# A change to a kernel

A Trainium2 kernel in raw Bass. Each change is traced through the code before it is run; then its result is given, and at the end why.

## The inputs

From the reference program:

~~~python
kernel_name = 'mk_hybrid_d1_jaxref_r8_7645d6'
~~~

The reference program's inputs, by name, type and shape:

~~~text
L0_attn_a_x: float32 [8, 256, 128]
L0_attn_a_Wq: float32 [128, 128]
L0_attn_a_Wk: float32 [128, 128]
L0_attn_a_Wv: float32 [128, 128]
L0_attn_a_Wo: float32 [128, 128]
L0_attn_b_qkv_w: float32 [384, 128]
L0_attn_b_qkv_b: float32 [384]
L0_attn_b_proj_w: float32 [128, 128]
L0_attn_b_proj_b: float32 [128]
L0_ffn_router_w: float32 [64, 128]
L0_ffn_e_bias: float32 [64]
L0_ffn_Wg: float32 [64, 128, 64]
L0_ffn_Wu: float32 [64, 128, 64]
L0_ffn_Wd: float32 [64, 64, 128]
L0_ffn_SWg: float32 [128, 128]
L0_ffn_SWu: float32 [128, 128]
L0_ffn_SWd: float32 [128, 128]
~~~

## The kernel

This version passes the check below. Parts that the changes do not touch are left out, as marked.

~~~python
from contextlib import ExitStack
import concourse.bass as bass
from concourse import mybir
F32 = mybir.dt.float32
F32R = mybir.dt.float32r
ALU = mybir.AluOpType
ACT = mybir.ActivationFunctionType
AX_X = mybir.AxisListType.X
P = 128
B, N = 8, 256
T = B * N
TILES = T // P
H, HD = 16, 8
E, I = 64, 64
PAIRS = E // 2
GROUPS = 4
GT = T // GROUPS
GTILES = GT // P
LT = 2 * GTILES
# ... lines 20 to 30 left out
FF_TOK = 512
FF_STEPS = T // FF_TOK
FF_PAIR = 2 * FF_TOK
FF_PAIRS = (PAIRS + 1) * FF_STEPS // 2
SCALE_B = HD ** -0.5
AHEAD = UNITS + 5
CR_GRP, CR_SCR = 2, 16
CR_WS, CR_HL, CR_H, CR_YD = 1, 2, 5, 5
ROUTE_SCALE = 2.5
C_ID, C_HS, C_ROT, C_COS, C_SIN, C_END = 0, 128, 144, 272, 784, 1296
class Steps:
    def __init__(self, eng, sem):
        self.eng, self.sem, self.n = eng, sem, 0
    def do(self, ins):
        ins.then_inc(self.sem, 1)
        self.n += 1
    def sync(self):
        self.eng.wait_ge(self.sem, self.n)
def hybrid(nc, x, consts, wA, wB, bqk, brow, rwT, wexp, out):
    ctx = ExitStack()
    def sem(name):
        return ctx.enter_context(nc.semaphore(name))
    c_d = nc.dram_tensor("routing_coefficients", [E, T], F32, kind="Internal").ap()
    with ctx:
# ... lines 55 to 61 left out
        eb_s = keep("eb_s", [P, E])
        rw_s = keep("rw_s", [P, E])
# ... lines 64 to 76 left out
        def bank(n, k=1):
            return ps[:, 512 * n:512 * (n + k)]
        with ExitStack() as att:
            def sb(name, shape, dt=F32):
                return att.enter_context(nc.sbuf_tensor(name, shape, dt))
            qt = sb("qt", [P, CHUNKS, T], F32R)
            kt = sb("kt", [P, CHUNKS, T], F32R)
# ... lines 84 to 119 left out
        with ExitStack() as late:
# ... lines 121 to 156 left out
                b_otok = [sb_(f"b_otok{g}", [P, 4, P]) for g in range(2)]
                b_oT = [sb_(f"b_oT{g}", [P, 4 * P]) for g in range(2)]
            with ExitStack() as ffn:
                def sb(name, shape, dt=F32):
                    return ffn.enter_context(nc.sbuf_tensor(name, shape, dt))
                xh = sb("xh", [P, T], F32R)
                xl = sb("xl", [P, T], F32R)
                wraw = [sb(f"wraw{s}", [P, 3 * P]) for s in range(2)]
# ... lines 165 to 176 stand in the diff
                    perm = sr("perm", [P, 2, P])
                    halves = sr("halves", [P, H])
                    f_xn = [sr(f"f_xn{g}", [P, GTILES, P]) for g in range(GROUPS)]
                    f_xT = [sr(f"f_xT{g}", [P, GT]) for g in range(GROUPS)]
                    f_off = [sr(f"f_off{g}", [P, GTILES]) for g in range(GROUPS)]
                    sc = two("sc", [P, LT, E])
                    sfc = sr("sfc", [P, LT, E])
                    top = [sr(f"top{k}", [P, LT * 8, w]) for k, w in enumerate((4, 2, 1))]
                    second = [sr(f"second{k}", [P, LT * 8, w]) for k, w in enumerate((4, 2, 1))]
                    lesser = [sr(f"lesser{k}", [P, LT * 8, w]) for k, w in enumerate((2, 1))]
                    gs = sr("gs", [P, LT, 12])
                    g8 = sr("g8", [P, LT, 8])
                    gr = sr("gr", [P, LT, 12])
                    gm = sr("gm", [P, LT, 8])
                    mk = sr("mk", [P, LT, E])
                    k8 = sr("k8", [P, LT, 8])
                    mr = sr("mr", [P, LT, E])
# ... lines 194 to 202 stand in the diff
                yT = sb("yT", [P, T])
        s_x = [sem(f"x_group_loaded{g}") for g in range(GROUPS)]
        s_id = sem("identity_loaded")
        s_wa = sem("a_weights_loaded")
        s_in = sem("late_inputs_loaded")
        s_bin = sem("b_inputs_loaded")
        s_out = sem("output_stored")
        s_phase = sem("phase_done")
# ... lines 211 to 214 left out
        s_wn = sem("natural_weights_ready")
# ... lines 216 to 257 left out
        s_natc = sem("rope_tables_ready")
# ... lines 259 to 271 left out
        s_bpv = sem("b_pv_in_psum")
        s_bev = sem("b_pv_copied")
        s_fstat = sem("f_stats_ready")
        s_fstd = sem("f_std_ready")
        s_foff = sem("f_offsets_ready")
        s_boff = sem("b_offsets_ready")
        s_fxn = sem("f_xn_ready")
# ... lines 279 to 284 stand in the diff
        s_cf = sem("coef_ready")
        s_cT = sem("coefT_in_psum")
        s_cst = [sem(f"coef_stored{g}") for g in range(2)]
        s_wl = [sem(f"expert_weights_loaded{s}") for s in range(2)]
        s_ws = sem("expert_weights_split")
        s_z = sem("zero_ready")
        s_g = sem("gate_in_psum")
        s_u_ = sem("up_in_psum")
        s_cl = [sem(f"expert_coefs_loaded{s}") for s in range(4)]
        s_sg = sem("silu_ready")
        s_h1 = sem("gate_up_ready")
# ... lines 296 to 306 left out
        def meet(eng, n):
            eng.sem_inc(s_phase, 1)
            eng.wait_ge(s_phase, 5 * n)
        def lap(f, i, g):
            return GROUPS * f + 2 * i + g + 1
        def group(i, g, width=GT):
            return bass.ds(i * (2 * width) + g * width, width)
        def tok(s, m=0, n=N):
            return slice(s * N + m, s * N + m + n)
        def side(g):
            return 3 * (g % 2)
        def gtok(g):
            return slice(g * GT, (g + 1) * GT)
        @block.sync
        def _(sp):
            x_tiles = x.rearrange("b (m p) d -> p (b m) d", p=P)
            def load_x(g):
                tiles = slice(g * GTILES, (g + 1) * GTILES)
                sp.dma_start(X[:, tiles, :], x_tiles[:, tiles, :]).then_inc(s_x[g], 16)
            load_x(0)
            sp.dma_start(cst[:, :], consts[:, C_ID:C_ID + P]).then_inc(s_id, 16)
            sp.dma_start(wa[:, :], wA).then_inc(s_wa, 16)
            for g in range(1, GROUPS):
                load_x(g)
            sp.dma_start(wo_b[:, :], wB[:, 3 * P:4 * P]).then_inc(s_in, 16)
            sp.dma_start(pb_s[:, :], brow[0:1, P:2 * P].broadcast_to([P, P])).then_inc(s_in, 16)
            sp.dma_start(eb_s[:, :], brow[0:1, 2 * P:2 * P + E].broadcast_to([P, E])).then_inc(s_in, 16)
            sp.dma_start(rw_s[:, :], rwT).then_inc(s_in, 16)
            def experts_phase(f):
                base = (PAIRS + 1) * f
# ... lines 337 to 345 stand in the diff
                            sp.dma_start(cbc[s][e * I:(e + 1) * I, :],
                                         row.rearrange("a n -> (a n)").partition_broadcast(I)).then_inc(s_cl[s], 16)
            def store_coefs(f):
                for i in range(GROUPS // 2):
                    for g in range(2):
                        sp.wait_ge(s_ch, lap(f, i, g) + CR_GRP)
# ... lines 352 to 364 stand in the diff
            sp.dma_start(wv_b[:, :], wB[:, 2 * P:3 * P]).then_inc(s_bin, 16)
# ... lines 366 to 378 stand in the diff
            experts_phase(1)
            out_tiles = out.rearrange("b (m p) d -> p (b m) d", p=P)
            for c in range(FF_STEPS):
# ... lines 382 to 387 stand in the diff
            def mm(o, l, r, start=True, stop=True, **kw):
                return pe.matmul(o, l, r, start=start, stop=stop, **kw)
            def rows(j):
                return slice(32 * j, 32 * (j + 1))
            def xn_transposed_a(g):
                pe.wait_ge(s_xn, g + 1)
                if g >= 1:
# ... lines 395 to 398 left out
            def project_a(g):
                if g == 0:
                    pe.wait_ge(s_wn, 2)
# ... lines 402 to 405 left out
                mm(bank(1), wn[:, 0:P], xT[g % 2][:, :])
                mm(bank(2), wn[:, P:2 * P], xT[g % 2][:, :]).then_inc(s_qk, 1)
            def values_a(g):
                if g >= 1:
                    pe.wait_ge(s_tab, g)
                for t in range(GTILES):
                    last = mm(bank(3 - side(g))[:, t * P:(t + 1) * P], xT[g % 2][:, t * P:(t + 1) * P],
                              wa[:, 2 * P:3 * P])
                last.then_inc(s_v, 1)
            def norms_a(g):
# ... lines 416 to 418 left out
                for k, sq in enumerate((sqq, sqk)):
                    for t in range(GTILES):
                        col = (k * GTILES + t) * H
                        last = mm(bank(side(g))[:, col:col + H], sq[:, t * P:(t + 1) * P], heads[:, :])
                last.then_inc(s_nrm, 1)
            def select_half(half, steps):
                for n, (table, src) in enumerate(steps):
                    for c in (2 * half, 2 * half + 1):
                        last = mm(bank(4 + c), table[rows(c), :, :].rearrange("p j r -> p (j r)"), src[rows(c), :],
# ... lines 428 to 457 left out
            def select_gk(g):
                pe.wait_ge(s_outL, 4 * g + 2)
                for v in range(4):
                    if v == 2:
                        pe.wait_ge(s_outR, 3 * g + 2)
                    last = mm(bank(4 + v), gks[:, v * P:(v + 1) * P], tabT[1][:, :])
                    if v % 2 == 1:
                        last.then_inc((s_selL, s_selR)[v // 2], 1)
            def select_gq(g):
                pe.wait_ge(s_outL, 4 * g + 3)
                mm(bank(4), gqs[:, :], tabT[0][:, :]).then_inc(s_selL, 1)
# ... lines 469 to 488 left out
            def diff(U):
# ... lines 490 to 492 left out
                for mt in range(MT):
                    for i in range(2):
                        last = mm(bank(i)[:, mt * N:(mt + 1) * N], kt[rows(j0 + i), c, tok(s, mt * P, P)],
                                  qt[rows(j0 + i), c, tok(s)], tile_position=(32 * (j0 + i), 0))
                last.then_inc(s_D, 1)
            def recip(U):
# ... lines 499 to 501 left out
                for mt in range(MT):
                    for i in range(2):
                        last = mm(bank(2 + i)[:, mt * N:(mt + 1) * N], gk[rows(j0 + i), c, tok(s, mt * P, P)],
                                  gq[rows(j0 + i), tok(s)], tile_position=(32 * (j0 + i), 0))
                last.then_inc(s_G, 1)
            def pv(v, s, c, w, out, keys=range(MT)):
                for mt in keys:
                    for j in range(4):
                        h = 4 * c + j
                        col = (j * MT + mt) * N
                        last = mm(out[rows(j), :],
# ... lines 513 to 534 left out
            def o_projected(s):
                pe.wait_ge(s_oTs, s + 1)
                for m in range(MT):
                    last = mm(bank(7)[:, m * P:(m + 1) * P], oT[:, m * P:(m + 1) * P], wa[:, 3 * P:4 * P])
# ... lines 539 to 566 left out
            def rope_tables():
                pe.wait_ge(s_perm, 1)
                pe.wait_ge(s_xh, lap(0, 1, 0))
                mm(bank(0), perm[:, 0, :], rope_in[:, 0:GT])
                mm(bank(2), perm[:, 0, :], rope_in[:, GT:2 * GT])
                for r in range(2):
                    last = mm(bank(4)[:, 2 * r:2 * r + 2], perm[:, r, :], bqk_s[:, :])
# ... lines 574 to 581 left out
            def project_b(g):
# ... lines 583 to 585 left out
                mm(bank(1), w2[:, 0, 0, :], b_xT[g % 2][:, :])
                mm(bank(2), w2[:, 0, 1, :], b_xT[g % 2][:, :]).then_inc(s_p1, 1)
                if g >= 1:
                    pe.wait_ge(s_u, 2 * g)
                mm(bank(3), w2[:, 1, 0, :], b_xT[g % 2][:, :])
                mm(bank(0), w2[:, 1, 1, :], b_xT[g % 2][:, :]).then_inc(s_p2, 1)
            def values_b(g):
                pe.wait_ge(s_u, 2 * g + 1)
                for t in range(GTILES):
                    last = mm(bank(1)[:, t * P:(t + 1) * P], b_xT[g % 2][:, t * P:(t + 1) * P], wv_b[:, :])
# ... lines 596 to 624 left out
            def b_score_step(U, nt, i):
                s, c, j0 = U // UNITS, U % UNITS // 2, 2 * (U % 2)
                return mm(bank(i)[:, nt * N:(nt + 1) * N], b_qt[rows(j0 + i), c, tok(s, nt * P, P)],
                          b_kt[rows(j0 + i), c, tok(s)], tile_position=(32 * (j0 + i), 0))
            def b_shifted_step(U, mt, i):
                s, c, j0 = U // UNITS, U % UNITS // 2, 2 * (U % 2)
                return mm(bank(2 + 2 * (U % 2) + i)[:, mt * N:(mt + 1) * N], b_kt[rows(j0 + i), c, tok(s, mt * P, P)],
# ... lines 632 to 663 left out
            def b_max_selected(s, half):
# ... lines 665 to 668 left out
                for c in range(2):
                    last = mm(bank(7)[:, c * N:(c + 1) * N], mxs[:, 2 * half + c, :], mxT[:, :])
# ... lines 671 to 696 left out
            def o_of_b():
# ... lines 698 to 707 left out
                def projected(c):
# ... lines 709 to 715 left out
                    for j in range(4):
                        last = mm(bank(4 * (c % 2) + 3)[:, j * P:(j + 1) * P], b_oT[c % 2][:, j * P:(j + 1) * P],
# ... lines 718 to 726 left out
            def spare(i, g):
                return 4 * i + 2 * g
            def f_transposed(f, i, g):
                pe.wait_ge(s_fxn, lap(f, i, g))
                for j in range(GTILES):
                    last = pe.transpose(bank(spare(i, g))[:, j * P:(j + 1) * P], f_xn[2 * i + g][:, j, :], ident)
                last.then_inc(s_fxnT, 1)
            def logits(f, i, g):
                pe.wait_ge(s_fxT, lap(f, i, g))
                for j in range(GTILES):
                    last = mm(bank(spare(i, g) + 1)[:, j * E:(j + 1) * E], f_xT[2 * i + g][:, j * P:(j + 1) * P],
                              rw_s[:, :])
                last.then_inc(s_lg, 1)
            def coefs_transposed(f, i):
# ... lines 741 to 749 stand in the diff
                else:
                    for g in range(2):
                        f_transposed(f, 0, g)
                    for g in range(2):
                        logits(f, 0, g)
                for g in range(2):
                    f_transposed(f, 1, g)
                if f == 0:
                    pe.wait_ge(s_ores, B)
                for g in range(2):
                    logits(f, 1, g)
# ... lines 761 to 773 stand in the diff
                p0 = FF_PAIRS * f
                def y(m, slot, side):
                    pe.wait_ge(s_hl, m + (1 + CR_HL))
                    ring = 2 * (slot % 2) + side
                    for k in range(2):
                        cols = slice(k * FF_TOK, (k + 1) * FF_TOK)
                        hi, lo = hh[ring][:, cols], hl[ring][:, cols]
                        for l, rhs in ((whi[slot], hi), (whi[slot], lo), (wlo[slot], hi)):
# ... lines 782 to 800 stand in the diff
                        for side in range(2):
                            for c in (2 * side, 2 * side + 1):
                                gate_up(i * (4 * FF_STEPS) + (s0 + (s + 1) * FF_STEPS + c), s, c, False)
                            y(i * 8 + (p0 + 2 * s + side), (s - 1) % 4, side)
                for side in range(2):
                    y(p0 + FF_PAIRS - 2 + side, 3, side)
                for c in range(FF_STEPS):
                    pe.wait_ge(s_yT, FF_STEPS * f + c + 1)
# ... lines 809 to 811 left out
                    last.then_inc(s_yP, 1)
                pe.wait_ge(s_yP, FF_STEPS * (f + 1))
            pe.sem_inc(s_yd, CR_YD)
            pe.wait_ge(s_id, 16)
            pe.wait_ge(s_wa, 16)
            prepare_a()
            meet(pe, 1)
# ... lines 819 to 825 stand in the diff
            samples_b()
            o_of_b()
# ... lines 828 to 834 stand in the diff
            st = Steps(act, s_act)
            def norm_std(stage, g):
                act.wait_ge(s_stat, GROUPS * stage + g + 1)
                act.activation(std[g][:, :], mv[g][:, :, 1], ACT.Sqrt, bias=eps_s[:, 0:1]).then_inc(s_std, 1)
            def xT_a(g):
                act.wait_ge(s_xnT, g + 1)
                act.activation(xT[g % 2][:, :], bank(side(g)), ACT.Copy).then_inc(s_xT, 1)
# ... lines 842 to 847 left out
            def highs_a(g):
                act.activation(qh[g % 2][:, :], bank(1), ACT.Copy)
                act.activation(kh[g % 2][:, :], bank(2), ACT.Copy).then_inc(s_hi, 1)
            def values_a(g):
# ... lines 852 to 854 left out
                act.activation(vt[:, g * GTILES:(g + 1) * GTILES, 0:H * VH]
                               .rearrange("p t (h c) -> p t h c", c=VH)[:, :, :, 0:HD],
                               bank(3 - side(g)).rearrange("p (t h d) -> p t h d", t=GTILES, d=HD), ACT.Copy
                               ).then_inc(s_vc, 1)
            def select_a(g, more):
# ... lines 860 to 863 left out
                act.activation(tabT[0][:, :], bank(4), ACT.Copy).then_inc(s_tq, 1)
# ... lines 865 to 875 left out
                act.activation(gk[:, 0:2, gtok(g)], left, ACT.Copy).then_inc(s_outL, 1)
                act.wait_ge(s_selL, 4 * g + 4)
                act.activation(gq[:, gtok(g)], bank(4), ACT.Copy).then_inc(s_outL, 1)
# ... lines 879 to 889 left out
            def samples_a():
                def logs(C, scale, bias, power):
                    w = rr[:, C % RR, :]
                    act.wait_ge(s_S, C + 1)
                    if bias is None:
                        st.do(act.activation(w, w, ACT.Ln))
                    else:
                        st.do(act.activation(w, w, ACT.Ln, scale=scale, bias=bias))
# ... lines 898 to 917 left out
            def rope_tables():
                act.wait_ge(s_nat, 1)
                act.wait_ge(s_sgn, 1)
                act.activation(cos_s[:, :], bank(0), ACT.Copy)
                act.activation(sin_s[:, :], bank(2), ACT.Copy, scale=sgn[:, 0:1])
                act.activation(b2[:, :, :], bank(4)[:, 0:4].rearrange("p (r k) -> p r k", k=2), ACT.Copy
                               ).then_inc(s_natc, 1)
# ... lines 925 to 932 left out
            def xT_b(g):
                act.wait_ge(s_xnT, GROUPS + g + 1)
                act.activation(b_xT[g % 2][:, :], bank(2), ACT.Copy).then_inc(s_xT, 1)
            def highs_b(g):
                for k, hi in enumerate((b_qh, b_kh)):
                    act.wait_ge(s_rope, 2 * g + k + 1)
                    last = act.activation(hi[g % 2][:, :], rope[k][:, :], ACT.Copy)
                last.then_inc(s_hi, 1)
            def select_q_b(g):
                act.wait_ge(s_selL, 4 * GROUPS + 2 * g + 1)
                act.activation(b_qt[:, 0:2, gtok(g)], bank(4, 2).rearrange("p (c n) -> p c n", c=2), ACT.Copy
# ... lines 944 to 948 left out
            def prepare_b():
                norm_std(1, 0)
                act.wait_ge(s_phase, 5 * 3)
# ... lines 952 to 966 left out
            def samples_b():
                def copy_out(n):
                    s, c = n // 2, n % 2 * 2
                    act.wait_ge(s_bpv, 2 * (n + 1))
                    act.activation(o_all[:, c:c + 2, tok(s)], bank(6).rearrange("p (c n) -> p c n", c=2), ACT.Copy
# ... lines 972 to 982 left out
            def o_of_b():
                for c in range(CHUNKS):
                    act.wait_ge(s_oT, B + c + 1)
                    act.activation(b_oT[c % 2][:, :], bank(4 * (c % 2) + 2), ACT.Copy).then_inc(s_oTs, 1)
            def spare(i, g):
                return 4 * i + 2 * g
# ... lines 989 to 998 left out
            def f_norm_copy(f, i):
                for g in range(2):
                    act.wait_ge(s_fxnT, lap(f, i, g))
                    act.activation(f_xT[2 * i + g][:, :], bank(spare(i, g)), ACT.Copy).then_inc(s_fxT, 1)
                    act.activation(xh[:, group(i, g)], bank(spare(i, g)), ACT.Copy).then_inc(s_xh, 1)
            def scores(f, i):
                for g in range(2):
                    act.wait_ge(s_lg, lap(f, i, g))
                    act.activation(sc[i][:, g * GTILES:(g + 1) * GTILES, :].rearrange("p t e -> p (t e)"),
                                   bank(spare(i, g) + 1)[:, 0:GTILES * E], ACT.Sigmoid).then_inc(s_sc, 1)
            def coef_copies(f, i):
# ... lines 1010 to 1016 stand in the diff
                    f_norm_std(f, 3)
                    act.wait_ge(s_fxn, 2)
                    f_norm_apply(f, 1)
                    act.wait_ge(s_xh, 2)
                    f_norm_copy(f, 1)
                else:
                    for g in range(GROUPS):
                        f_norm_std(f, g)
                    f_norm_apply(f, 0)
                    f_norm_copy(f, 0)
                    f_norm_apply(f, 1)
                    scores(f, 0)
                    f_norm_copy(f, 1)
                scores(f, 1)
# ... lines 1031 to 1051 stand in the diff
                    for s in range(4):
                        for c in range(FF_STEPS):
                            n = i * (4 * FF_STEPS) + (s0 + (s + 1) * FF_STEPS + c)
                            silu(n, c, n - 1)
                            if c % 2 == 0:
                                side = c // 2
                                high(i * 8 + (p0 + 2 * s + side + 1), (2 * (s % 2) + side + 3) % 4)
                end = p0 + FF_PAIRS
                high(end - 1, 3)
                for c in range(FF_STEPS):
                    act.wait_ge(s_yd, end - 1 + c // 2 + CR_YD)
                    act.activation(yT[:, c * FF_TOK:(c + 1) * FF_TOK], bank(c), ACT.Copy).then_inc(s_yT, 1)
                act.wait_ge(s_yT, FF_STEPS * (f + 1))
            act.sem_inc(s_ch, CR_GRP)
            prepare_a()
            act.wait_ge(s_outL, 4 * GROUPS)
            meet(act, 1)
# ... lines 1069 to 1075 stand in the diff
            samples_b()
            o_of_b()
            act.wait_ge(s_oTs, B + CHUNKS)
# ... lines 1079 to 1085 stand in the diff
            def natural(w):
                return w.rearrange("p (u g d) -> p g d u", g=2, d=HD)
            def stacked(w):
                return w.rearrange("p (g d u) -> p g d u", g=2, d=HD)
            def selectors():
                pool.memset(sel[:, :, :, :].rearrange("p s j r -> p (s j r)").bitcast(F32), 0.0)
                pool.memset(nsel[:, :, :, :].rearrange("p s j r -> p (s j r)").bitcast(F32), 0.0)
                pool.memset(gks[:, :].bitcast(F32), 0.0).then_inc(s_pool, 1)
# ... lines 1094 to 1120 left out
            def prepare_a():
                pool.memset(one_c[:, :], 1.0)
                pool.wait_ge(s_wa, 16)
                pool.tensor_copy(natural(wn[:, 0:P]), stacked(wa[:, 0:P])).then_inc(s_wn, 1)
                pool.tensor_scalar(natural(wn[:, P:2 * P]), stacked(wa[:, P:2 * P]), -2.0, None, ALU.mult
                                   ).then_inc(s_wn, 1)
# ... lines 1127 to 1132 left out
            def rope_weights():
# ... lines 1134 to 1147 left out
                last.then_inc(s_wn, 1)
                pool.wait_ge(s_wn, 3)
# ... lines 1150 to 1168 left out
                                   ).then_inc(s_pbx, 1)
            def split(raw, slot, n, loaded):
                pool.wait_ge(s_wl[raw], loaded)
                pool.sem_inc(s_mark, 1)
                pool.tensor_copy(whi[slot][:, :], wraw[raw][:, :]).then_inc(s_whi, 1)
                pool.wait_ge(s_whi, n)
                pool.tensor_tensor(wlo[slot][:, :], wraw[raw][:, :], whi[slot][:, :],
                                   ALU.subtract).then_inc(s_ws, 1)
# ... lines 1177 to 1183 stand in the diff
                        split(s % 2, s, i * 4 + (w0 + 2 + s), i * 32 + 16 * (loads[s % 2] + s // 2 + 1))
# ... lines 1185 to 1191 stand in the diff
            pool.wait_ge(s_sel, 2)
            meet(pool, 1)
            samples_a()
            pool.wait_ge(s_S, CHUNKS * B)
# ... lines 1196 to 1202 stand in the diff
            samples_b()
            pool.wait_ge(s_pbx, 1)
# ... lines 1205 to 1211 stand in the diff
            st = Steps(dve, s_dve)
            def norm_stats(stage, g, done):
                for j in range(GTILES):
                    st.do(dve.bn_stats(stats[g % GROUPS][:, j, :], X[:, g * GTILES + j, :]))
                st.sync()
                for j in range(GTILES):
                    last = dve.bn_aggr(mv[g][:, j, :], stats[g][:, j, :])
                last.then_inc(done, 1)
            def norm_scale(stage, g):
                dve.wait_ge(s_std, GROUPS * stage + g + 1)
                st.do(dve.reciprocal(rstd[g][:, :], std[g][:, :]))
            def norm_apply(g, to, done):
                for j in range(GTILES):
                    last = dve.tensor_scalar(to[:, j, :], X[:, g * GTILES + j, :], mv[g][:, j, 0:1],
                                             rstd[g][:, j:j + 1], ALU.subtract, ALU.mult)
                last.then_inc(done, 1)
            def blocks():
# ... lines 1229 to 1232 left out
                st.do(dve.tensor_reduce(an[:, 0:4], ones[:, 24:28, :], AX_X, ALU.add))
# ... lines 1234 to 1236 left out
            def lows_a(g):
                dve.wait_ge(s_hi, g + 1)
                dve.tensor_tensor(ql[g % 2][:, :], bank(1), qh[g % 2][:, :], ALU.subtract)
                dve.tensor_tensor(kl[g % 2][:, :], bank(2), kh[g % 2][:, :], ALU.subtract).then_inc(s_lo, 1)
            def tables_a(g):
                cols = 2 * GTILES * H
                nrm = bank(side(g))[:, 0:cols]
# ... lines 1244 to 1247 left out
                st.do(dve.tensor_scalar(an[:, :], nrm, -1.0, 1.0, ALU.mult, ALU.add))
                st.do(dve.tensor_copy(tb[:, :, 6], nrm))
                st.sync()
                st.do(dve.tensor_tensor(tb[:, :, 7], nrm, tb[:, :, 6], ALU.subtract))
                st.do(dve.scalar_tensor_tensor(an_abs[:, :], an[:, :], -1.0, an[:, :], ALU.mult, ALU.max))
                st.do(dve.tensor_scalar(an_cls[:, :, 0], an[:, :], 0.0, None, ALU.is_gt))
                st.do(dve.tensor_scalar(an_cls[:, :, 1], an[:, :], 0.0, None, ALU.is_le))
                st.sync()
                st.do(dve.reciprocal(an_rec[:, :], an_abs[:, :]))
                dve.tensor_copy(tb[:, :, 4:6], an_cls[:, :, :])
                st.sync()
                st.do(dve.tensor_scalar(an_hl[:, :, 0], an_rec[:, :], A_MOST, None, ALU.min))
                st.sync()
                st.do(dve.scalar_tensor_tensor(an_hl[:, :, 1], an_rec[:, :], A_MOST, an_hl[:, :, 0],
                                               ALU.min, ALU.subtract))
                st.sync()
                dve.tensor_tensor(tb[:, :, 0:4].rearrange("p n (c e) -> p n c e", e=2),
                                  an_cls[:, :, :].unsqueeze(3).broadcast_to([P, cols, 2, 2]),
                                  an_hl[:, :, :].unsqueeze(2).broadcast_to([P, cols, 2, 2]),
# ... lines 1267 to 1302 left out
            def step(*instructions):
                st.do(instructions[-1])
                st.sync()
            def tiles(op):
                for j in range(LT):
# ... lines 1308 to 1310 left out
            def route_bests(f, i):
                dve.wait_ge(s_sc, lap(f, i, 1))
                step(dve.tensor_tensor(sfc[:, :, :], sc[i][:, :, :],
                                       eb_s[:, :].unsqueeze(1).broadcast_to([P, LT, E]), ALU.add))
# ... lines 1315 to 1330 left out
            def route_experts(f, i):
                step(dve.tensor_tensor(mk[:, :, :].rearrange("p t (g e) -> p (t g) e", e=8), by_group,
                                       gm[:, :, :].rearrange("p t g -> p (t g)").unsqueeze(2)
                                       .broadcast_to([P, LT * 8, 8]), ALU.mult))
# ... lines 1335 to 1341 left out
                if i == 1:
                    dve.wait_ge(s_cT, lap(f, 0, 1))
                dve.scalar_tensor_tensor(coef[:, :, :], wsel[:, :, :], ROUTE_SCALE,
                                         wrec[:, :].unsqueeze(2).broadcast_to([P, LT, E]),
                                         ALU.mult, ALU.mult).then_inc(s_cf, 1)
            def marks():
                st.do(dve.memset(gs[:, :, 8:12], BIG))
# ... lines 1349 to 1356 stand in the diff
                st.sync()
                dve.scalar_tensor_tensor(f_off[g][:, :], mv[g][:, :, 0], -1.0, rstd[g][:, :],
                                         ALU.mult, ALU.mult).then_inc(s_foff, 1)
            def f_apply_here(g):
                norm_apply(g, f_xn[g], s_fxn)
            def f_copies_here(g):
                dve.wait_ge(s_fxnT, g + 1)
                dve.tensor_copy(f_xT[g][:, :], bank(2 * g)).then_inc(s_fxT, 1)
# ... lines 1365 to 1371 stand in the diff
                st.sync()
                st.do(dve.tensor_reduce(sgn[:, :], halves[:, :], AX_X, ALU.add))
                st.sync()
                dve.tensor_scalar(sgn[:, :], sgn[:, :], -2.0, 1.0, ALU.mult, ALU.add).then_inc(s_sgn, 1)
            def prepare_f(f):
                if f == 1:
                    marks()
# ... lines 1379 to 1393 left out
            def samples_a():
                def clamp(U):
# ... lines 1396 to 1399 left out
                    at = slice(U % 2 * UC, (U % 2 + 1) * UC)
                    dve.tensor_scalar(xr[:, C % XR, at], bank(0, 2), 0.0, None, ALU.max).then_inc(s_N, 1)
                def ratio(U):
                    C = U // 2
                    at = slice(U % 2 * UC, (U % 2 + 1) * UC)
# ... lines 1405 to 1419 left out
                def normalise(s):
                    dve.wait_ge(s_oP, s + 1)
                    raw = bank(6, 2).rearrange("p (m h x) -> p m h x", m=MT, x=32)
                    st.do(dve.reciprocal(rden[:, :, :], raw[:, :, :, HD]))
# ... lines 1424 to 1481 left out
            def prepare_b():
# ... lines 1483 to 1500 left out
                def lows_b(g):
                    dve.wait_ge(s_hi, GROUPS + g + 1)
                    for lo, hi, k in ((b_ql, b_qh, 0), (b_kl, b_kh, 1)):
                        last = dve.tensor_tensor(lo[g % 2][:, :], rope[k][:, :], hi[g % 2][:, :], ALU.subtract)
# ... lines 1505 to 1513 left out
                dve.wait_ge(s_phase, 5 * 3)
# ... lines 1515 to 1524 left out
            def samples_b():
# ... lines 1526 to 1531 left out
                def max_split(s):
# ... lines 1533 to 1538 left out
                    st.do(dve.tensor_scalar(rows[:, :, :, :, 0], whole, -1.0, None, ALU.mult))
                    st.sync()
                    for t in range(MT):
                        last = dve.scalar_tensor_tensor(rows[:, t, :, :, 1], whole[:, t], -1.0, rows[:, t, :, :, 0],
                                                        ALU.mult, ALU.subtract)
# ... lines 1544 to 1549 left out
                def shift(s, half):
# ... lines 1551 to 1553 left out
                    cs = slice(2 * half, 2 * half + 2)
# ... lines 1555 to 1569 left out
            def o_of_b():
                def normalise(c, half):
# ... lines 1572 to 1575 left out
                    st.do(dve.reciprocal(den, raw[:, :, :, HD]))
# ... lines 1577 to 1594 left out
            def experts(f):
                s0 = (PAIRS + 1) * FF_STEPS * f
                p0 = FF_PAIRS * f
                def gate_up(n, m, c):
                    if c % 2 == 0:
                        dve.wait_ge(s_hl, m + (CR_HL - 1))
                    dve.wait_ge(s_sg, n + 1)
                    dve.wait_ge(s_u_, n + 1)
                    dve.tensor_tensor(hf[c // 2][:, c % 2 * FF_TOK:(c % 2 + 1) * FF_TOK], sg[c % 2][:, :],
                                      bank(5 + 2 * (c % 2)), ALU.mult).then_inc(s_h1, 1)
                def low(m, ring):
                    dve.wait_ge(s_hh, m + 1)
                    dve.wait_ge(s_yd, m + (CR_YD - 3))
                    dve.tensor_tensor(hl[ring][:, :], hf[ring % 2][:, :], hh[ring][:, :], ALU.subtract).then_inc(s_hl, 1)
                def weigh(n, s, side):
                    dve.wait_ge(s_h1, n + 2)
                    dve.tensor_tensor(hf[side][:, :], hf[side][:, :], cbc[s][:, side * FF_PAIR:(side + 1) * FF_PAIR],
                                      ALU.mult).then_inc(s_h, 1)
                for side in range(2):
                    for c in (2 * side, 2 * side + 1):
                        gate_up(s0 + c, p0 + side, c)
                    dve.wait_ge(s_h1, s0 + 2 * side + 2)
                    dve.sem_inc(s_h, 1)
                    if side == 1:
                        low(p0, 2)
                with dve.Fori(0, PAIRS // 4) as i:
                    for s in range(4):
                        for side in range(2):
                            n = i * (4 * FF_STEPS) + (s0 + (s + 1) * FF_STEPS + 2 * side)
                            m = i * 8 + (p0 + 2 * (s + 1) + side)
                            for k in range(2):
                                gate_up(n + k, m, 2 * side + k)
                            if side == 0:
                                dve.wait_ge(s_cl[s], i * 32 + (8 * PAIRS * f + 32))
# ... lines 1629 to 1631 left out
                def residual(c):
                    dve.wait_ge(s_yP, FF_STEPS * f + c + 1)
# ... lines 1634 to 1636 left out
                if f == 1:
                    for c in range(FF_STEPS):
                        residual(c)
                    dve.wait_ge(s_res, FF_STEPS * (f + 1))
                    return
                dve.wait_ge(s_hl, FF_PAIRS + CR_HL)
                dve.sem_inc(s_phase, 1)
                residual(0)
                for c in range(FF_STEPS):
                    dve.wait_ge(s_res, c + 1)
                    norm_stats(1, c, s_stat)
                    if c + 1 < FF_STEPS:
                        residual(c + 1)
                    norm_scale(1, c)
                    st.sync()
                    dve.scalar_tensor_tensor(b_off[c][:, :], mv[c][:, :, 0], -1.0, rstd[c][:, :],
                                             ALU.mult, ALU.mult).then_inc(s_boff, 1)
            dve.sem_inc(s_hl, CR_HL)
            dve.sem_inc(s_h, CR_H)
            dve.memset(eps_s[:, :], 1e-5).then_inc(s_eps, 1)
            prepare_a()
            dve.wait_ge(s_outR, 3 * GROUPS)
# ... lines 1659 to 1665 stand in the diff
            o_of_b()
# ... lines 1667 to 1673 stand in the diff
    import numpy as np
    g, d, u = (a.ravel() for a in np.meshgrid(np.arange(2), np.arange(HD), np.arange(UNITS), indexing="ij"))
    head = 2 * u + g
    return head * HD + d, head, d
def _constants():
    import numpy as np
    c = np.zeros((P, C_END), np.float32)
    c[:, C_ID:C_ID + P] = np.eye(P, dtype=np.float32)
# ... lines 1682 to 1695 left out
def _layout(w):
# ... lines 1697 to 1705 left out
    wexp = np.zeros((PAIRS + 1, P, 3 * P), np.float32)
    for k, n in enumerate(("ffn_Wg", "ffn_Wu")):
        wexp[:PAIRS, :, k * P:(k + 1) * P] = w[n].reshape(PAIRS, 2, P, I).transpose(0, 2, 1, 3).reshape(PAIRS, P, P)
    wexp[:PAIRS, :, 2 * P:3 * P] = w["ffn_Wd"].reshape(PAIRS, P, P)
    for k, n in enumerate(("ffn_SWg", "ffn_SWu", "ffn_SWd")):
        wexp[PAIRS, :, k * P:(k + 1) * P] = w[n]
    return {"x": w["attn_a_x"], "consts": consts, "wA": wA, "wB": wB, "bqk": bqk,
            "brow": brow, "rwT": w["ffn_router_w"].T, "wexp": wexp}
def kernel(**inputs):
# ... lines 1715 to 1724 left out
    for i, (shape, dtype) in enumerate(_OUTS):
# ... lines 1726 to 1730 left out
~~~

## The check

Each version is built for the chip and then run in the instruction-level simulator with its race detector on. The run must end, and the outputs must be finite and agree with the reference within bounds. A version can fail by a data race, a semaphore race, a deadlock, NaN or inf, wrong values, a read of memory that it has not written, or a refusal by the build. The simulator fills memory that was never written with NaN and refuses most reads of bytes that still belong to an earlier tile.

## Change 1, to the kernel above

~~~diff
--- before.py
+++ after.py
@@ -165,12 +165,14 @@
                 whi = [sb(f"whi{s}", [P, 3 * P], F32R) for s in range(4)]
                 wlo = [sb(f"wlo{s}", [P, 3 * P], F32R) for s in range(4)]
                 zr = sb("zr", [P, FF_TOK], F32R)
+                sg = [sb(f"sg{s}", [P, FF_TOK]) for s in range(2)]
                 cT = [sb(f"cT{g}", [E, GT]) for g in range(2)]
                 with ExitStack() as rtr:
                     def sr(name, shape, dt=F32):
                         return rtr.enter_context(nc.sbuf_tensor(name, shape, dt))
                     def two(name, shape, dt=F32):
                         return [sr(f"{name}{g}", shape, dt) for g in range(2)]
+                    coef = sr("coef", [P, LT, E])
                     rope_in = sr("rope_in", [P, 2 * GT])
                     w_in = sr("w_in", [P, 2 * P])
                     bqk_s = sr("bqk_s", [P, 2])
@@ -194,9 +196,7 @@
                     wsel = sr("wsel", [P, LT, E])
                     wsum = sr("wsum", [P, LT])
                     wrec = sr("wrec", [P, LT])
-                    coef = sr("coef", [P, LT, E])
                 cbc = [sb(f"cbc{s}", [P, T]) for s in range(4)]
-                sg = [sb(f"sg{s}", [P, FF_TOK]) for s in range(2)]
                 hf = [sb(f"hf{s}", [P, FF_PAIR]) for s in range(2)]
                 hh = [sb(f"hh{s}", [P, FF_PAIR], F32R) for s in range(4)]
                 hl = [sb(f"hl{s}", [P, FF_PAIR], F32R) for s in range(4)]
@@ -279,6 +279,7 @@
         s_fxnT = sem("f_xnT_in_psum")
         s_fxT = sem("f_xT_ready")
         s_xh = sem("x_high_ready")
+        s_xl = sem("x_low_ready")
         s_ch = sem("coefT_ready")
         s_lg = sem("logits_in_psum")
         s_sc = sem("scores_ready")
@@ -337,9 +338,10 @@
                 p0 = FF_PAIRS * f
                 with sp.Fori(0, PAIRS // 4) as i:
                     for s in range(4):
-                        sp.wait_ge(s_ws, i * 4 + (base + s + CR_WS))
-                        sp.dma_start(wraw[s % 2][:, :], wexp[bass.ds(i * 4 + s, 1), :, :].rearrange("a p n -> p (a n)")
-                                     ).then_inc(s_wl[s % 2], 16)
+                        sp.wait_ge(s_ws, i * 4 + (base + s + 1 + CR_WS))
+                        sp.dma_start(wraw[(s + 1) % 2][:, :],
+                                     wexp[bass.ds(i * 4 + s + 1, 1), :, :].rearrange("a p n -> p (a n)")
+                                     ).then_inc(s_wl[(s + 1) % 2], 16)
                         sp.wait_ge(s_h, i * 8 + (p0 + 2 * s - 4 + CR_H))
                         for e in range(2):
                             row = c_d[bass.ds(i * 8 + (2 * s + e), 1), :]
@@ -352,13 +354,17 @@
                         sp.dma_start(c_d[:, group(i, g)], cT[g][:, :]).then_inc(s_cst[g], 16)
                 for g in range(2):
                     sp.wait_ge(s_cst[g], 2 * 16 * (f + 1) + CR_SCR)
-            def load_shared(f):
-                sp.dma_start(wraw[1][:, :], wexp[PAIRS]).then_inc(s_wl[1], 16)
+            def load_first(f):
+                if f == 0:
+                    sp.dma_start(wraw[0][:, :], wexp[PAIRS]).then_inc(s_wl[0], 16)
+            def load_second(f):
+                sp.wait_ge(s_ws, (PAIRS + 1) * f + 1 + CR_WS)
+                sp.dma_start(wraw[0][:, :], wexp[0]).then_inc(s_wl[0], 16)
             for s in range(2):
                 sp.sem_inc(s_cst[s], CR_SCR)
             meet(sp, 1)
             sp.wait_ge(s_X, B * UNITS)
-            load_shared(0)
+            load_first(0)
             sp.dma_start(rope_in[:, :], consts[:, C_COS:C_END]).then_inc(s_bin, 16)
             sp.dma_start(w_in[:, :], wB[:, 0:2 * P]).then_inc(s_bin, 16)
             sp.dma_start(bqk_s[:, :], bqk).then_inc(s_bin, 16)
@@ -366,13 +372,14 @@
             sp.dma_start(bv_s[:, :], brow[0:1, 0:P].broadcast_to([P, P])).then_inc(s_bin, 16)
             sp.wait_ge(s_in, 16 * 4)
             sp.wait_ge(s_bin, 16 * 5)
+            load_second(0)
             sp.sem_inc(s_phase, 1)
             store_coefs(0)
             sp.wait_ge(s_phase, 5 * 2)
             experts_phase(0)
             meet(sp, 3)
             meet(sp, 4)
-            load_shared(1)
+            load_second(1)
             sp.sem_inc(s_phase, 1)
             store_coefs(1)
             sp.wait_ge(s_phase, 5 * 5)
@@ -382,6 +389,7 @@
                 sp.wait_ge(s_res, FF_STEPS + c + 1)
                 tiles = slice(c * GTILES, (c + 1) * GTILES)
                 sp.dma_start(out_tiles[:, tiles, :], X[:, tiles, :]).then_inc(s_out, 16)
+            sp.wait_ge(s_wl[0], 16 * (PAIRS + 3))
             sp.wait_ge(s_out, 16 * FF_STEPS)
         @block.tensor
         def _(pe):
@@ -741,9 +749,19 @@
                 pe.wait_ge(s_cf, 2 * f + i + 1)
                 for g in range(2):
                     for j in range(GTILES):
-                        last = pe.transpose(bank(spare(i, g) + 1)[0:E, j * P:(j + 1) * P],
+                        last = pe.transpose(bank(2 * g + 1)[0:E, j * P:(j + 1) * P],
                                             coef[:, g * GTILES + j, :], ident)
                     last.then_inc(s_cT, 1)
+            def gate_up(n, slot, chunk, first):
+                cols = slice(chunk * FF_TOK, (chunk + 1) * FF_TOK)
+                hi, lo = whi[slot], wlo[slot]
+                for b, read, done in ((0, s_sg, s_g), (1, s_h1, s_u_)):
+                    if not first:
+                        pe.wait_ge(read, n - 1)
+                    for k, (l, r) in enumerate(((hi, xh), (hi, xl), (lo, xh))):
+                        last = mm(bank(4 + 2 * (chunk % 2) + b), l[:, b * P:(b + 1) * P], r[:, cols],
+                                  start=(k == 0), stop=(k == 2))
+                    last.then_inc(done, 1)
             def prepare_f(f):
                 if f == 0:
                     pe.wait_ge(s_oTs, B)
@@ -761,13 +779,21 @@
                 coefs_transposed(f, 0)
                 if f == 0:
                     rope_tables()
+                    pe.wait_ge(s_natc, 1)
+                pe.wait_ge(s_sc, lap(f, 1, 1))
+                pe.wait_ge(s_xh, lap(f, 1, 1))
+                pe.wait_ge(s_xl, FF_STEPS * f + 2)
+                pe.wait_ge(s_ws, (PAIRS + 1) * f + 1 + CR_WS)
+                for c in range(2):
+                    gate_up((PAIRS + 1) * FF_STEPS * f + c, 3, c, True)
+                pe.wait_ge(s_z, f + 1)
+                for k in range(24):
+                    mm(bank(2 * (k % 2)), zr[:, 0:P], zr[:, :], start=True, stop=False, skip_group_check=True)
+                pe.wait_ge(s_ch, lap(f, 0, 1) + CR_GRP)
                 coefs_transposed(f, 1)
-                pe.wait_ge(s_z, f + 1)
-                pe.wait_ge(s_ch, lap(f, 0, 1) + CR_GRP)
-                if f == 0:
-                    pe.wait_ge(s_natc, 1)
-                for c in range(FF_STEPS):
-                    mm(bank(c), zr[:, 0:P], zr[:, :], start=True, stop=False, skip_group_check=True)
+                for g in range(2):
+                    pe.wait_ge(s_ch, lap(f, 1, g) + CR_GRP)
+                    mm(bank(2 * g + 1), zr[:, 0:P], zr[:, :], start=True, stop=False, skip_group_check=True)
             def experts(f):
                 s0 = (PAIRS + 1) * FF_STEPS * f
                 w0 = (PAIRS + 1) * f
@@ -782,19 +808,9 @@
                             last = mm(bank(2 * side + k), l[:, 2 * P:3 * P], rhs, start=False, stop=False,
                                       skip_group_check=True)
                     last.then_inc(s_yd, 1)
-                def gate_up(n, slot, chunk, first):
-                    cols = slice(chunk * FF_TOK, (chunk + 1) * FF_TOK)
-                    hi, lo = whi[slot], wlo[slot]
-                    for b, read, done in ((0, s_sg, s_g), (1, s_h1, s_u_)):
-                        if not first:
-                            pe.wait_ge(read, n - 1)
-                        for k, (l, r) in enumerate(((hi, xh), (hi, xl), (lo, xh))):
-                            last = mm(bank(4 + 2 * (chunk % 2) + b), l[:, b * P:(b + 1) * P], r[:, cols],
-                                      start=(k == 0), stop=(k == 2))
-                        last.then_inc(done, 1)
-                pe.wait_ge(s_ws, w0 + 1 + CR_WS)
-                for c in range(FF_STEPS):
-                    gate_up(s0 + c, 3, c, c < 2)
+                pe.wait_ge(s_xl, FF_STEPS * (f + 1))
+                for c in range(2, FF_STEPS):
+                    gate_up(s0 + c, 3, c, False)
                 with pe.Fori(0, PAIRS // 4) as i:
                     for s in range(4):
                         pe.wait_ge(s_ws, i * 4 + (w0 + 2 + s + CR_WS))
@@ -819,7 +835,7 @@
             samples_a()
             prepare_f(0)
             pe.wait_ge(s_cT, GROUPS)
-            meet(pe, 2)
+            pe.sem_inc(s_phase, 1)
             experts(0)
             meet(pe, 3)
             prepare_b()
@@ -828,7 +844,7 @@
             meet(pe, 4)
             prepare_f(1)
             pe.wait_ge(s_cT, 2 * GROUPS)
-            meet(pe, 5)
+            pe.sem_inc(s_phase, 1)
             experts(1)
         @block.scalar
         def _(act):
@@ -1010,7 +1026,12 @@
                 for g in range(2):
                     act.wait_ge(s_cT, lap(f, i, g))
                     act.wait_ge(s_cst[g], 16 * (2 * f + i) + CR_SCR)
-                    act.activation(cT[g][:, :], bank(spare(i, g) + 1)[0:E, :], ACT.Copy).then_inc(s_ch, 1)
+                    act.activation(cT[g][:, :], bank(2 * g + 1)[0:E, :], ACT.Copy).then_inc(s_ch, 1)
+            def silu(n, c, sg_used):
+                act.wait_ge(s_g, n + 1)
+                if sg_used is not None:
+                    act.wait_ge(s_h1, sg_used)
+                act.activation(sg[c % 2][:, :], bank(4 + 2 * (c % 2)), ACT.Silu).then_inc(s_sg, 1)
             def prepare_f(f):
                 if f == 0:
                     scores(f, 0)
@@ -1031,21 +1052,18 @@
                 coef_copies(f, 0)
                 if f == 0:
                     rope_tables()
+                for c in range(2):
+                    silu((PAIRS + 1) * FF_STEPS * f + c, c, None)
                 coef_copies(f, 1)
             def experts(f):
                 s0 = (PAIRS + 1) * FF_STEPS * f
-                def silu(n, c, sg_used):
-                    act.wait_ge(s_g, n + 1)
-                    if sg_used is not None:
-                        act.wait_ge(s_h1, sg_used)
-                    act.activation(sg[c % 2][:, :], bank(4 + 2 * (c % 2)), ACT.Silu).then_inc(s_sg, 1)
                 def high(m, ring):
                     act.wait_ge(s_h, m + (1 + CR_H))
                     act.wait_ge(s_yd, m + (CR_YD - 3))
                     act.activation(hh[ring][:, :], hf[ring % 2][:, :], ACT.Copy).then_inc(s_hh, 1)
                 p0 = FF_PAIRS * f
-                for c in range(FF_STEPS):
-                    silu(s0 + c, c, s0 + c - 1 if s0 + c >= 2 else None)
+                for c in range(2, FF_STEPS):
+                    silu(s0 + c, c, s0 + c - 1)
                     if c == 2:
                         high(p0, 2)
                 with act.Fori(0, PAIRS // 4) as i:
@@ -1069,7 +1087,7 @@
             samples_a()
             prepare_f(0)
             act.wait_ge(s_ch, GROUPS + CR_GRP)
-            meet(act, 2)
+            act.sem_inc(s_phase, 1)
             experts(0)
             act.sem_inc(s_phase, 1)
             prepare_b()
@@ -1079,7 +1097,7 @@
             meet(act, 4)
             prepare_f(1)
             act.wait_ge(s_ch, 2 * GROUPS + CR_GRP)
-            meet(act, 5)
+            act.sem_inc(s_phase, 1)
             experts(1)
         @block.gpsimd
         def _(pool):
@@ -1177,7 +1195,7 @@
             def experts(f):
                 w0 = (PAIRS + 1) * f
                 p0 = FF_PAIRS * f
-                loads = ((PAIRS // 2) * f, (PAIRS // 2 + 1) * f + 1)
+                loads = ((PAIRS // 2 + 1) * f + 1, (PAIRS // 2) * f)
                 with pool.Fori(0, PAIRS // 4) as i:
                     for s in range(4):
                         pool.wait_ge(s_yd, i * 8 + (p0 + 2 * s - 4 + CR_YD))
@@ -1185,7 +1203,7 @@
                 pool.wait_ge(s_ws, w0 + PAIRS + 1 + CR_WS)
             def prepare_experts(f):
                 pool.memset(zr[:, :].bitcast(F32), 0.0).then_inc(s_z, 1)
-                split(1, 3, (PAIRS + 1) * f + 1, 16 * ((PAIRS // 2 + 1) * f + 1))
+                split(0, 3, (PAIRS + 1) * f + 1, 16 * ((PAIRS // 2 + 1) * f + 1))
             pool.sem_inc(s_ws, CR_WS)
             prepare_a()
             pool.wait_ge(s_vone, 1)
@@ -1196,7 +1214,7 @@
             prepare_experts(0)
             rope_weights()
             pool.wait_ge(s_ws, 1 + CR_WS)
-            meet(pool, 2)
+            pool.sem_inc(s_phase, 1)
             experts(0)
             meet(pool, 3)
             prepare_b()
@@ -1205,7 +1223,7 @@
             meet(pool, 4)
             prepare_experts(1)
             pool.wait_ge(s_ws, PAIRS + 2 + CR_WS)
-            meet(pool, 5)
+            pool.sem_inc(s_phase, 1)
             experts(1)
         @block.vector
         def _(dve):
@@ -1349,8 +1367,8 @@
             def lows(f, i):
                 for g in range(2):
                     dve.wait_ge(s_xh, lap(f, i, g))
-                    st.do(dve.tensor_tensor(xl[:, group(i, g)], f_xT[2 * i + g][:, :], xh[:, group(i, g)],
-                                            ALU.subtract))
+                    dve.tensor_tensor(xl[:, group(i, g)], f_xT[2 * i + g][:, :], xh[:, group(i, g)],
+                                      ALU.subtract).then_inc(s_xl, 1)
             def f_offset(f, g):
                 dve.wait_ge(s_fstd, GROUPS * f + g + 1)
                 st.do(dve.reciprocal(rstd[g][:, :], std[g][:, :]))
@@ -1365,7 +1383,7 @@
                 dve.tensor_copy(xh[:, group(0, g)], bank(2 * g)).then_inc(s_xh, 1)
                 dve.wait_ge(s_fxT, g + 1)
                 dve.wait_ge(s_xh, g + 1)
-                st.do(dve.tensor_tensor(xl[:, group(0, g)], f_xT[g][:, :], xh[:, group(0, g)], ALU.subtract))
+                dve.tensor_tensor(xl[:, group(0, g)], f_xT[g][:, :], xh[:, group(0, g)], ALU.subtract).then_inc(s_xl, 1)
             def rope_signs():
                 first = ident.rearrange("p (h d) -> p h d", d=HD)[:, :, 0:HD // 2]
                 st.do(dve.tensor_reduce(halves[:, :], first, AX_X, ALU.add))
@@ -1659,7 +1677,9 @@
             meet(dve, 1)
             samples_a()
             prepare_f(0)
-            meet(dve, 2)
+            dve.wait_ge(s_cT, GROUPS)
+            dve.wait_ge(s_wn, 3)
+            dve.sem_inc(s_phase, 1)
             experts(0)
             prepare_b()
             samples_b()
@@ -1667,7 +1687,8 @@
             dve.wait_ge(s_ores, B + CHUNKS)
             meet(dve, 4)
             prepare_f(1)
-            meet(dve, 5)
+            dve.wait_ge(s_cT, 2 * GROUPS)
+            dve.sem_inc(s_phase, 1)
             experts(1)
 _OUTS = [((8, 256, 128), "float32")]
 def _feature_order():
~~~

### Trace

1. Hunks in order.
- Allocation: `sg` moves ahead of `rtr`. `coef` moves to the front of `rtr`.
- New semaphore `s_xl`.
- SP `experts_phase`: loads are shifted by one, so pair `i*4+s+1` goes to `wraw[(s+1)%2]`, with the `s_ws` wait one higher.
- `load_shared` becomes `load_first` (only for f == 0) and `load_second`. A final wait on `s_wl[0]` is added.
- PE: `coefs_transposed` uses banks 1 and 3. `gate_up` is hoisted and chunks 0 and 1 run in `prepare_f`. There are 24 zero matmuls on banks 0 and 2, and one each on 1 and 3.
- ACT: `silu` is hoisted, with two calls before `coef_copies(f, 1)`.
- Meets 2 and 5 become bare increments on PE, ACT, Pool and DVE. DVE gains waits on `s_cT` and `s_wn`.
- Pool: `loads` is swapped and the shared split reads `wraw[0]`.
- DVE: the `xl` writes increment `s_xl`.

2. Space under the moved buffers. T=2048, GT=512, GTILES=4, LT=8. From the base of `rtr`: coef 0..2048, rope_in to 6144, w_in to 7168, bqk_s to 7176, perm to 8200, halves to 8264, f_xn to 16456, f_xT to 24648, f_off to 24712, sc to 28808, sfc to 30856, top to 32648, second to 34440, lesser to 35208, gs/g8/gr/gm to 36488, mk, k8, mr to 40840, wsel to 42888, then wsum and wrec to 42952. The later overlay is cbc 0..32768, hf to 40960, hh from 40960. Alignment padding may shift this slightly. The total hardly grows.

3. Can an engine that no longer waits in meet 2 overwrite a live router buffer? cbc is written only by SP, which still has `sp.wait_ge(s_phase, 5 * 2)`. So coef, rope_in, w_in and perm are covered. hf lies over second, lesser, gs..mr, of which the printed lines show gs, gm and mk used on DVE, and DVE first waits `s_cT, GROUPS`, which follows every coef write. hh[0] overlaps wsel and wsum. ACT's first `high` uses ring 2, then 3, then 0, all behind `s_h` from DVE. sg is outside `rtr`, so the early `silu` touches no router buffer. This closes.

4. Does `s_phase >= 10` admit a foreign increment? ACT's third increment follows `experts(0)`, which needs cbc through `s_cl`, loaded by SP after its wait on 10. DVE and PE depend on the same coefficients, and Pool's `meet(pool, 3)` follows `s_yd` progress. No third increment can come before all five second ones. The same holds for 25.

5. PSUM. Early `gate_up` chunk 0 uses banks 4 and 5, chunk 1 uses 6 and 7. Banks 4 and 6 held the i=1 transposes, read by ACT copies ending in `s_xh`. Banks 5 and 7 held logits, read before `s_sc`. PE waits on `lap(f, 1, 1)` of both. For f=0 ACT's `rope_tables` reads banks 0, 2, 4, and `pe.wait_ge(s_natc, 1)` precedes reuse. Banks 1 and 3 for the second coefficient transpose come after `s_ch` reaches `lap(f,0,1)+2`, and each zero matmul there waits for its own copy. Repeated start=True zeros in banks 0 and 2 leave zero with the written bits set, and nothing but PE touches them then.

6. Is there a cycle? ACT's `silu` waits on `s_g`, and PE's early `gate_up` waits on `s_sc` and `s_xh` (issued earlier by ACT, for f == 0 the first two `s_xh` by DVE), `s_xl >= 4f+2` (DVE) and `s_ws >= 33f+2` (Pool). No printed step of these needs the second coefficient copy. Chunks 0 and 1 read tokens 0..1023, which are `group(0,0)` and `group(0,1)`, the first two `s_xl` counts. Chunks 2 and 3 wait for `4(f+1)`. No cycle is visible.

7. Weight stream, phase 0. `load_first(0)` puts wexp[32] in wraw[0], so `s_wl[0]`=16. Pool splits with loaded=16, and `s_ws` becomes 2. `load_second(0)` waits for 2 and puts wexp[0] in wraw[0], giving 32. Trip i=0, s=0: wait 2, wexp[1] to wraw[1]. s=1: wait 3 (pair 0 split), wexp[2] to wraw[0], 48. Pool's s=0 needs 16*(1+0+1)=32, s=2 needs 48. Middle trip i=3, s=2 needs 96+48=144, nine loads, which are two plus seven: agrees.

8. Last trip, i=7, s=3: `s_ws >= 28+5=33` means the shared split and pairs 0..30 are done, so wraw[0] is free. The load is `wexp[bass.ds(32, 1)]`, inside the 33 rows, and lands in wraw[0] as load 18, value 288. Pool's last phase-0 wait on `s_wl[0]` is 224+48=272. So nobody in phase 0 consumes or waits for load 18.

9. Who consumes it? For f=1 `load_first` is neither called nor active. `split(0, 3, 34, 16 * (17 + 1))` waits for 288 and reads wraw[0]. The shared expert for phase 1 is thus the data fetched at the end of phase 0, carried in wraw[0] across `prepare_b`, `samples_b` and `o_of_b`. The counts agree, and the final 16*(PAIRS+3)=560 is 18+17 loads.

10. Do those bytes survive the B phase? wraw is made by `ffn.enter_context` under `with ExitStack() as ffn:`. The B buffers `b_otok`, `b_oT` are made one level deeper than `late`, in a block that closes before `ffn` opens at the same level. The two blocks therefore reuse one address range. wraw[0] sits at 16384..17920 of that range, after xh and xl. The block's other members (lines 121 to 156) are left out, so the exact B tensor there is not printed.

11. Could both fit apart? ffn takes xh+xl 16 KiB, wraw 3, whi and wlo 12, zr 2, sg 4, cT 4, cbc 32, hf 8, hh 16, hl 16, yT 8: 121 KiB. `b_qt` and `b_kt`, indexed by chunk and all 2048 tokens, would be 32 KiB each with four chunks, `o_all` likewise, so a B block beyond 18 KiB is very likely. The synchronization agrees: ACT holds most of `prepare_b` behind phase 15, and the removed `load_shared(1)` stood after `meet(sp, 4)`, when B is finished.

12. Is the DMA at least ordered before a B write? SP issues it, then runs `meet(sp, 3)`, which does not wait on `s_wl[0]`. The Trainium skill says the only ordering an author has for a DMA is its full completion semaphore. The only wait for 288 is Pool's, after meet 4. So no wait on the load's own semaphore stands between the DMA write and a B write into those bytes. In time the DMA would likely land first, then B overwrites it and Pool splits B's data as the shared expert's weights, giving wrong values too.

13. Weighing. The router overlay, PSUM reuse, phase counts and weight counts close. The prefetched shared expert in wraw[0] lives through a phase whose buffers share its block, with no wait on `s_wl[0]` between. The forecast is a data race at the first B write over wraw[0], with wrong values behind it. The remaining doubt is the unprinted layout of the B block.

Verdict before the run: it fails with a data race (chance of passing: 27 in 100).

### Result

The version read memory that it had not written, or went out of bounds.

~~~text
RuntimeError: Attempt to read data for sbuf tensor wraw0 (id: 122) accessed memory that's potentially conflicting with
  - b_qt (line 133, 
~~~

## Trying a fix

Steps 9 and 10 found this: the refused read is Pool's phase 1 split of `wraw0`, and the overlapping B tensor is `b_qt`, line 133; the message is cut there. The repair tried here drains phase 0's last load before B, reloads `wexp[PAIRS]` after meet 4, and recounts `s_wl[0]`.

~~~diff
--- before.py
+++ after.py
@@ -356,6 +356,5 @@
                     sp.wait_ge(s_cst[g], 2 * 16 * (f + 1) + CR_SCR)
             def load_first(f):
-                if f == 0:
-                    sp.dma_start(wraw[0][:, :], wexp[PAIRS]).then_inc(s_wl[0], 16)
+                sp.dma_start(wraw[0][:, :], wexp[PAIRS]).then_inc(s_wl[0], 16)
             def load_second(f):
                 sp.wait_ge(s_ws, (PAIRS + 1) * f + 1 + CR_WS)
@@ -378,6 +377,8 @@
             sp.wait_ge(s_phase, 5 * 2)
             experts_phase(0)
+            sp.wait_ge(s_wl[0], 16 * (PAIRS // 2 + 2))
             meet(sp, 3)
             meet(sp, 4)
+            load_first(1)
             load_second(1)
             sp.sem_inc(s_phase, 1)
@@ -390,5 +391,5 @@
                 tiles = slice(c * GTILES, (c + 1) * GTILES)
                 sp.dma_start(out_tiles[:, tiles, :], X[:, tiles, :]).then_inc(s_out, 16)
-            sp.wait_ge(s_wl[0], 16 * (PAIRS + 3))
+            sp.wait_ge(s_wl[0], 16 * (PAIRS + 4))
             sp.wait_ge(s_out, 16 * FF_STEPS)
         @block.tensor
@@ -1196,5 +1197,5 @@
                 w0 = (PAIRS + 1) * f
                 p0 = FF_PAIRS * f
-                loads = ((PAIRS // 2 + 1) * f + 1, (PAIRS // 2) * f)
+                loads = ((PAIRS // 2 + 2) * f + 1, (PAIRS // 2) * f)
                 with pool.Fori(0, PAIRS // 4) as i:
                     for s in range(4):
@@ -1204,5 +1205,5 @@
             def prepare_experts(f):
                 pool.memset(zr[:, :].bitcast(F32), 0.0).then_inc(s_z, 1)
-                split(0, 3, (PAIRS + 1) * f + 1, 16 * ((PAIRS // 2 + 1) * f + 1))
+                split(0, 3, (PAIRS + 1) * f + 1, 16 * ((PAIRS // 2 + 2) * f + 1))
             pool.sem_inc(s_ws, CR_WS)
             prepare_a()
~~~

SP waits for 288 before meet 3, so no load is in flight over `b_qt`. The reload makes 304, which the shared split awaits; pair 0 makes 320, matching `loads` of 19 plus one, and the last load makes 576. `load_second(1)` still follows the split through `s_ws` at 35. No buffer grows. The remaining risk is a fault in phase 1 that the refusal hid, or a left-out line that writes B memory before meet 3. Chance of passing: 80 in 100.

The patched version passed the check.

The run confirms that the reload, the recount and the wait for 288 together let the check pass; it was not run on a chip. The message names `wraw0` and `b_qt`, not the reading instruction, and step 10 left the B tensor open. That the reader is Pool's phase 1 split follows from the code, since the printed lines read `wraw` only in `split`; line 133 is left out, so the overlap itself rests on the message. By the code the reload is what removes the refused read, and the wait for 288 only makes SP wait for phase 0's last load before B. The patch cures the fault. It gives up carrying the shared expert across the B phase and keeps the one-ahead pair loads. The 18th `wraw[0]` load of each phase is now waited for but read by nobody; a last trip written out without it could leave it out (not run). No run tested the wait for 288 or the recounted 576 alone.

## Why change 1 failed

The deciding rule is the check's: most reads of bytes now held by another tensor are refused. Before the change `load_shared(1)` fetched the shared expert anew after `meet(sp, 4)`, so no expert weight had to survive the B phase. By the code, a chip would be harmed too: B data would serve as shared-expert weights (not run).

The trace in hindsight. Steps 8 to 11 reached the cause. Step 13 ranked its outcome wrongly: it put "a data race at the first B write over wraw[0]" first. The check printed above says the simulator "refuses most reads of bytes that still belong to an earlier tile". Data carried through a buffer that B overwrites meets a refusal of this kind when the load is ordered before B's write, and before any value is compared. A race rests on a missing order, not on how long the transfer takes, and the message reports none. Step 12 looked only for a wait on `s_wl[0]`, and the run reported no race at B's writes over wraw[0].

In the failing version nothing in phase 0 waits for 288, yet its run reported no race between the late load and B's writes. The patched version adds that wait before `meet(sp, 3)`. The counts 272, 288 and 560 and the 121 KiB sum recount correctly.

To carry over. When a load is moved earlier so that its data must live through another phase, check whether that phase's buffers share the address range. If they do and that phase writes those bytes, a wait that orders the load does not save the data: keep it elsewhere or load it again after the phase.
